# A change to a kernel

A Trainium2 kernel in Tile for eight cores. Each change is traced through the code before it is run; then its result is given, and at the end why.

## The inputs

From the reference program:

~~~python
kernel_name = 'mk_adaln_d1_jaxref_r4_254cea'
~~~

The reference program's inputs, by name, type and shape, before any split over the cores:

~~~text
L0_attn_x: bfloat16 [4, 2048, 256]
L0_attn_qkv_w: bfloat16 [256, 768]
L0_attn_qkv_b: bfloat16 [768]
L0_attn_out_w: bfloat16 [256, 256]
L0_attn_out_b: bfloat16 [256]
L0_ffn_gate_w: bfloat16 [16, 256]
L0_ffn_gate_bias: bfloat16 [16]
L0_ffn_w1: bfloat16 [16, 192, 256]
L0_ffn_w2: bfloat16 [16, 256, 192]
L0_ffn_w3: bfloat16 [16, 192, 256]
L0_ffn_ws1: bfloat16 [192, 256]
L0_ffn_ws2: bfloat16 [256, 192]
L0_ffn_ws3: bfloat16 [192, 256]
L0_c: bfloat16 [4, 256]
L0_wmod: bfloat16 [256, 1536]
~~~

## The kernel

This version passes the check below.

~~~python
import numpy as np
import ml_dtypes
from concourse import mybir
import concourse.bass as bass
BF = mybir.dt.bfloat16
F32 = mybir.dt.float32
I32 = mybir.dt.int32
ACT = mybir.ActivationFunctionType
OP = mybir.AluOpType
AX = mybir.AxisListType
B, T, D = 4, 2048, 256
H, HD = 16, 16
E, I = 16, 192
NCH = 4
MT = 26
FREE = 256
def input_shard_spec():
    ab = ("core_a", "core_b")
    return {"L0_attn_x": (ab, None, None), "L0_c": (ab, None)}
def _tables():
    bf = ml_dtypes.bfloat16
    inv = 1.0 / 10000.0 ** (np.arange(0, HD, 2, dtype=np.float32) / HD)
    fr = np.arange(T, dtype=np.float32)[:, None] * inv[None, :].astype(np.float32)
    rope = np.concatenate([np.sin(fr), np.cos(fr)], -1).astype(np.float32)
    S = rope[:, 0::2].T
    C = rope[:, 1::2].T
    C16 = np.concatenate([C, C], 0)
    S16 = np.concatenate([S, S], 0)
    tab = np.zeros((2, 128, 2, T), np.float32)
    mask = np.zeros((2, 128, 64), np.float32)
    for par in range(2):
        perm = np.concatenate(
            [np.concatenate([t * 128 + par * 64 + np.arange(64), t * 128 + (1 - par) * 64 + np.arange(64)]) for t in range(16)]
        )
        tab[par, :, 0] = np.tile(C16[:, perm], (8, 1))
        tab[par, :, 1] = np.tile(S16[:, perm], (8, 1))
        p = np.arange(64)
        mask[par, :64] = (p[:, None] <= p[None, :]).astype(np.float32)
        mask[par, 64:] = float(par)
    p = np.arange(128)
    cols = np.stack(
        [(p // 16) % 2 == 0, (p // 16) % 2 == 1, p % 32 == 16, p % 32 == 0], 1
    ).astype(np.float32)
    misc = np.zeros((128, 136), np.float32)
    misc[:, :128] = np.eye(128)
    misc[:, 128:136] = (p[:, None] // 16) == np.arange(8)[None, :]
    return tab.astype(bf), mask.astype(bf), cols, misc.astype(bf), np.eye(128, dtype=np.float32)
def kernel(tc, ins, outs):
    nc = tc.nc
    out = outs[0]
    x = ins["L0_attn_x"]
    tab, mask, cols, misc, ident32 = _tables()
    tab_d = nc.inline_tensor(tab, name="ropetab")
    mask_d = nc.inline_tensor(mask, name="masktab")
    cols_d = nc.inline_tensor(cols, name="colstab")
    misc_d = nc.inline_tensor(misc, name="misctab")
    id32_d = nc.inline_tensor(ident32, name="ident32tab")
    idx16 = np.zeros((128, 2, 16), np.int32)
    idx16[:] = 15 - np.arange(16)[None, None, :]
    idx4 = np.zeros((128, 8), np.int32)
    idx4[:] = 3 - (np.arange(8) % 4)[None, :]
    idx_d = nc.inline_tensor(np.concatenate([idx16.reshape(128, 32), idx4], 1), name="idxtab")
    comb_d = [nc.dram_tensor(f"comb_dram{c}", [E, 256], BF) for c in range(NCH)]
    from contextlib import ExitStack
    with ExitStack() as st:
        const = st.enter_context(tc.sbuf_pool(name="const", bufs=1))
        wk = st.enter_context(tc.sbuf_pool(name="wk", bufs=2))
        pp = st.enter_context(tc.sbuf_pool(name="pp", bufs=4))
        rp = st.enter_context(tc.sbuf_pool(name="rp", bufs=8))
        ps_s = st.enter_context(tc.psum_pool(name="ps_s", bufs=2))
        ps_a = st.enter_context(tc.psum_pool(name="ps_a", bufs=1))
        ps_y = st.enter_context(tc.psum_pool(name="ps_y", bufs=1))
        ps_g = st.enter_context(tc.psum_pool(name="ps_g", bufs=2))
        def gu(shape, dt, name):
            return ps_g.tile(shape, dt, name=name, tag="gu")
        pid = nc.sync.partition_id()
        par = nc.sync.snap(pid % 2)
        opar = nc.sync.snap(1 - par)
        def raw(shape, name):
            return rp.tile(shape, BF, name=name, tag="raw")
        xt = [raw([128, 4, D], f"xt{c}") for c in range(NCH)]
        xv = x[:, :, :].rearrange("b (t two i) d -> (b two) i t d", two=2, i=64)
        c_col = const.tile([128, 2], BF, name="c_col")
        nc.scalar.dma_start(out=c_col[:], in_=ins["L0_c"][0, :].rearrange("(k p) -> p k", p=128))
        wqkv = [raw([128, 768], f"wqkv{k}") for k in range(2)]
        wmod = const.tile([128, 2, 1536], BF, name="wmod")
        nc.sync.dma_start(out=xt[0][0:64], in_=xv[bass.ds(par, 1), :, 0:4, :])
        nc.sync.dma_start(out=xt[0][64:128], in_=xv[bass.ds(opar, 1), :, 0:4, :])
        nc.scalar.dma_start(out=wmod[:], in_=ins["L0_wmod"][:, :].rearrange("(k p) n -> p k n", p=128))
        for k in range(2):
            nc.scalar.dma_start(out=wqkv[k][:], in_=ins["L0_attn_qkv_w"][128 * k : 128 * k + 128, :])
        miscs = const.tile([128, 136], BF, name="miscs")
        nc.gpsimd.dma_start(out=miscs[:], in_=misc_d[:, :])
        identb = miscs[:, 0:128]
        colc = const.tile([128, 4], F32, name="colc")
        nc.gpsimd.dma_start(out=colc[:], in_=cols_d[:, :])
        brow = const.tile([1, 768], BF, name="brow")
        nc.gpsimd.dma_start(out=brow[:], in_=ins["L0_attn_qkv_b"][:].rearrange("(o n) -> o n", o=1))
        rtab = const.tile([128, 2, T], BF, name="rtab")
        tv = tab_d[:, :, :, :]
        nc.sync.dma_start(out=rtab[:, :, 0:512], in_=tv[bass.ds(par, 1), :, :, 0:512])
        for c in range(1, NCH):
            nc.sync.dma_start(out=xt[c][0:64], in_=xv[bass.ds(par, 1), :, 4 * c : 4 * c + 4, :])
            nc.sync.dma_start(out=xt[c][64:128], in_=xv[bass.ds(opar, 1), :, 4 * c : 4 * c + 4, :])
        maskt = const.tile([128, 64], BF, name="maskt")
        nc.sync.dma_start(out=maskt[:], in_=mask_d[:, :, :][bass.ds(par, 1), :, :])
        nc.sync.dma_start(out=rtab[:, :, 512:], in_=tv[bass.ds(par, 1), :, :, 512:])
        xo = const.tile([128, 8, D], BF, name="xo")
        xo_v = x[:, :, :].rearrange("b (cq tt two i) d -> (b two) tt i cq d", two=2, i=64, tt=2)
        for tt in range(2):
            nc.sync.dma_start(out=xo[64 * tt : 64 * tt + 64], in_=xo_v[bass.ds(par, 1), tt, :, :, :])
        wo_raw = const.tile([128, 2, D], BF, name="wo_raw")
        nc.gpsimd.dma_start(out=wo_raw[:], in_=ins["L0_attn_out_w"][:, :].rearrange("(k p) n -> p k n", p=128))
        obrow = const.tile([1, D], BF, name="obrow")
        nc.gpsimd.dma_start(out=obrow[:], in_=ins["L0_attn_out_b"][:].rearrange("(o n) -> o n", o=1))
        gw_raw = const.tile([16, D], BF, name="gw_raw")
        nc.gpsimd.dma_start(out=gw_raw[:], in_=ins["L0_ffn_gate_w"][:, :])
        gb16 = const.tile([128, E], BF, name="gb16")
        nc.gpsimd.dma_start(out=gb16[:], in_=ins["L0_ffn_gate_bias"][:].rearrange("(o n) -> o n", o=1).broadcast_to([128, E]))
        id32 = const.tile([128, 128], F32, name="id32")
        nc.gpsimd.dma_start(out=id32[:], in_=id32_d[:, :])
        idxt = const.tile([128, 40], I32, name="idxt")
        nc.gpsimd.dma_start(out=idxt[:], in_=idx_d[:, :])
        KE = const.tile([128, 2, T], BF, name="KE")
        KO = const.tile([128, 2, T], BF, name="KO")
        QE = const.tile([128, 2, 1024], BF, name="QE")
        QO = const.tile([128, 2, 1024], BF, name="QO")
        V = const.tile([128, 16, H, 17], BF, name="V")
        w1T = const.tile([128, 2, MT * 128], BF, name="w1T")
        w3T = const.tile([128, 2, MT * 128], BF, name="w3T")
        w2T = const.tile([128, MT, D], BF, name="w2T")
        nc.gpsimd.memset(V[:, :, :, 16:17], 1.0)
        ones1 = const.tile([1, 128], BF, name="ones1")
        nc.vector.memset(ones1[:], 1.0)
        mhalf = const.tile([128, 16], F32, name="mhalf")
        nc.gpsimd.memset(mhalf[:], -0.5)
        ctan = const.tile([128, 2], F32, name="ctan")
        nc.scalar.activation(ctan[:], c_col[:], ACT.Tanh, scale=0.5)
        csil = const.tile([128, 2], BF, name="csil")
        chalf = const.tile([128, 2], F32, name="chalf")
        nc.vector.tensor_scalar(out=chalf[:], in0=c_col[:], scalar1=0.5, scalar2=None, op0=OP.mult)
        nc.vector.scalar_tensor_tensor(out=csil[:], in0=ctan[:], scalar=1.0, in1=chalf[:], op0=OP.add, op1=OP.mult)
        csb = const.tile([128, 2, 128], BF, name="csb")
        nc.vector.tensor_copy(out=csb[:], in_=csil[:].unsqueeze(2).broadcast_to([128, 2, 128]))
        mps = gu([128, 12], F32, "mps")
        for j in range(12):
            for k in range(2):
                nc.tensor.matmul(mps[:, j : j + 1], lhsT=wmod[:, k, 128 * j : 128 * j + 128], rhs=csil[:, k : k + 1], start=(k == 0), stop=(k == 1))
        modc = const.tile([128, 12], F32, name="modc")
        nc.vector.tensor_copy(out=modc[:], in_=mps[:])
        opc = const.tile([128, 12], F32, name="opc")
        nc.vector.tensor_scalar(out=opc[:], in0=modc[:], scalar1=1.0, scalar2=None, op0=OP.add)
        sab = const.tile([128, 2], BF, name="sab")
        nc.vector.tensor_copy(out=sab[:], in_=modc[:, 0:2])
        Wp = [raw([128, 4, 256], f"Wp{k}") for k in range(2)]
        bp = const.tile([1, 4, 256], BF, name="bp")
        engs = [nc.vector, nc.scalar]
        def perm(dst, src, eng_i):
            s = src.rearrange("p (h j two) -> p h two j", h=H, two=2)
            da = dst[:, 0, :].rearrange("p (h two j) -> p h two j", h=H, two=2)
            db = dst[:, 1, :].rearrange("p (h two j) -> p h two j", h=H, two=2)
            if eng_i == 0:
                nc.vector.tensor_copy(out=da, in_=s)
                nc.vector.tensor_scalar(out=db[:, :, 0, :], in0=s[:, :, 1, :], scalar1=-1.0, scalar2=None, op0=OP.mult)
                nc.vector.tensor_copy(out=db[:, :, 1, :], in_=s[:, :, 0, :])
            else:
                nc.scalar.copy(da, s)
                nc.scalar.mul(db[:, :, 0, :], s[:, :, 1, :], -1.0)
                nc.scalar.copy(db[:, :, 1, :], s[:, :, 0, :])
        for k in range(2):
            for qk in range(2):
                perm(Wp[k][:, 2 * qk : 2 * qk + 2, :], wqkv[k][:, 256 * qk : 256 * qk + 256], k)
        for qk in range(2):
            perm(bp[:, 2 * qk : 2 * qk + 2, :], brow[:, 256 * qk : 256 * qk + 256], qk)
        bps = gu([128, 10], F32, "bps")
        for j in range(10):
            for k in range(2):
                lw = Wp[k][:, j // 2, 128 * (j % 2) : 128 * (j % 2) + 128] if j < 8 else wqkv[k][:, 512 + 128 * (j - 8) : 640 + 128 * (j - 8)]
                nc.tensor.matmul(bps[:, j : j + 1], lhsT=lw, rhs=sab[:, k : k + 1], start=(k == 0), stop=False)
            lb = bp[:, j // 2, 128 * (j % 2) : 128 * (j % 2) + 128] if j < 8 else brow[:, 512 + 128 * (j - 8) : 640 + 128 * (j - 8)]
            nc.tensor.matmul(bps[:, j : j + 1], lhsT=lb, rhs=ones1[:, 0:1], start=False, stop=True)
        bcol = const.tile([128, 10], F32, name="bcol")
        nc.vector.tensor_copy(out=bcol[:], in_=bps[:])
        bvb = const.tile([128, 2], BF, name="bvb")
        nc.vector.tensor_copy(out=bvb[:], in_=bcol[:, 8:10])
        Ws = const.tile([128, 2, 4, 256], BF, name="Ws")
        Wv = const.tile([128, 2, 256], BF, name="Wv")
        for k in range(2):
            nc.vector.tensor_scalar(out=Ws[:, k], in0=Wp[k][:], scalar1=opc[:, 2 + k : 3 + k], scalar2=None, op0=OP.mult)
            nc.vector.tensor_scalar(out=Wv[:, k], in0=wqkv[k][:, 512:768], scalar1=opc[:, 2 + k : 3 + k], scalar2=None, op0=OP.mult)
        eps5 = 1e-5
        def proj(c):
            xn = wk.tile([128, 4, D], BF, name="xn")
            mv = wk.tile([128, 4, 2], F32, name="mv")
            for t in range(4):
                s6 = wk.tile([128, 6], F32, name="s6")
                nc.vector.bn_stats(out=s6[:], in_=xt[c][:, t, :])
                nc.vector.bn_aggr(out=mv[:, t, :], in_=s6[:])
            ve = wk.tile([128, 4], F32, name="ve")
            nc.vector.tensor_scalar(out=ve[:], in0=mv[:, :, 1], scalar1=eps5, scalar2=None, op0=OP.add)
            rs = wk.tile([128, 4], F32, name="rs")
            nc.gpsimd.tensor_tensor(out=rs[:], in0=ve[:], in1=mhalf[:, 0:4], op=OP.pow)
            yield
            for t in range(4):
                nc.vector.tensor_scalar(out=xn[:, t, :], in0=xt[c][:, t, :], scalar1=mv[:, t, 0:1], scalar2=rs[:, t : t + 1], op0=OP.subtract, op1=OP.mult)
            yield
            tp = gu([128, 2, 4, 128], BF, "tp")
            for t in range(4):
                for k in range(2):
                    nc.tensor.transpose(tp[:, k, t, :], xn[:, t, 128 * k : 128 * k + 128], identb)
            cs = slice(512 * c, 512 * c + 512)
            xnT = wk.tile([128, 2, 4, 128], BF, name="xnT")
            nc.vector.tensor_copy(out=xnT[:], in_=tp[:])
            yield
            own = xnT
            rto = rtab[:, :, cs].rearrange("p s (t f) -> p s t f", t=4)
            for g in range(2):
                q1 = gu([128, 2, 4, 64], F32, "q1")
                for ab in range(2):
                    for k in range(2):
                        nc.tensor.matmul(q1[:, ab], lhsT=Ws[:, k, ab, 128 * g : 128 * g + 128], rhs=own[:, k, :, 0:64], start=(k == 0), stop=(k == 1))
                ta = wk.tile([128, 2, 256], BF, name="ta_q")
                for ab in range(2):
                    nc.vector.scalar_tensor_tensor(
                        out=ta[:, ab].rearrange("p (t f) -> p t f", t=4), in0=q1[:, ab], scalar=bcol[:, 2 * ab + g : 2 * ab + g + 1],
                        in1=rto[:, ab, :, 0:64], op0=OP.add, op1=OP.mult)
                qs = wk.tile([128, 256], BF, name="qs")
                nc.vector.tensor_tensor(out=qs[:], in0=ta[:, 0], in1=ta[:, 1], op=OP.add)
                nc.vector.tensor_scalar(out=QE[:, g, 256 * c : 256 * c + 256], in0=qs[:], scalar1=colc[:, 0:1], scalar2=None, op0=OP.mult)
                nc.vector.tensor_scalar(out=QO[:, g, 256 * c : 256 * c + 256], in0=qs[:], scalar1=colc[:, 1:2], scalar2=None, op0=OP.mult)
                yield
                ta = wk.tile([128, 2, 512], BF, name="ta_k")
                for ab in range(2):
                    k1 = gu([128, 512], F32, "k1")
                    for k in range(2):
                        nc.tensor.matmul(k1[:], lhsT=Ws[:, k, 2 + ab, 128 * g : 128 * g + 128], rhs=xnT[:, k].rearrange("p t f -> p (t f)"), start=(k == 0), stop=(k == 1))
                    nc.vector.scalar_tensor_tensor(
                        out=ta[:, ab], in0=k1[:], scalar=bcol[:, 4 + 2 * ab + g : 5 + 2 * ab + g], in1=rtab[:, ab, cs], op0=OP.add, op1=OP.mult)
                    yield
                ks = wk.tile([128, 512], BF, name="ks")
                nc.vector.tensor_tensor(out=ks[:], in0=ta[:, 0], in1=ta[:, 1], op=OP.add)
                nc.vector.tensor_scalar(out=KE[:, g, cs], in0=ks[:], scalar1=colc[:, 0:1], scalar2=colc[:, 2:3], op0=OP.mult, op1=OP.add)
                nc.vector.tensor_scalar(out=KO[:, g, cs], in0=ks[:], scalar1=colc[:, 1:2], scalar2=colc[:, 3:4], op0=OP.mult, op1=OP.add)
                yield
            for t2 in range(2):
                vp = gu([128, 2, 256], F32, "vp")
                for t in range(2):
                    tt = 4 * c + 2 * t2 + t
                    for k in range(2):
                        nc.tensor.matmul(vp[:, t], lhsT=xnT[:, k, 2 * t2 + t, :], rhs=Wv[:, k, :], start=(k == 0), stop=(k == 1))
                    nc.vector.tensor_copy(out=V[:, tt, :, 0:16], in_=vp[:, t].rearrange("p (h d) -> p h d", h=H))
                yield
        gab = const.tile([128, 2, D], F32, name="gab")
        Wo = const.tile([128, 2, D], BF, name="Wo")
        obg = const.tile([1, D], BF, name="obg")
        gwT = const.tile([128, 2, E], F32, name="gwT")
        def wprep_small():
            gp = gu([128, 2, D], F32, "gp")
            for j, off in ((0, 512), (1, 1280)):
                for k in range(2):
                    nc.tensor.matmul(gp[:, j], lhsT=csb[:, k, :], rhs=wmod[:, k, off : off + 256], start=(k == 0), stop=(k == 1))
            sg = wk.tile([128, 2, D], F32, name="sg", tag="yg")
            ag = wk.tile([128, 2, D], F32, name="ag", tag="yg")
            nc.vector.tensor_scalar(out=sg[:], in0=gp[:], scalar1=0.0, scalar2=2.0, op0=OP.is_ge, op1=OP.mult)
            nc.vector.tensor_scalar(out=sg[:], in0=sg[:], scalar1=-1.0, scalar2=None, op0=OP.add)
            nc.vector.tensor_tensor(out=ag[:], in0=sg[:], in1=gp[:], op=OP.mult)
            nc.vector.scalar_tensor_tensor(out=gab[:], in0=ag[:], scalar=0.25, in1=sg[:], op0=OP.max, op1=OP.mult)
            nc.vector.tensor_tensor(out=Wo[:], in0=wo_raw[:], in1=gab[:, 0:1, :].broadcast_to([128, 2, D]), op=OP.mult)
            yield
            op = gu([1, D], F32, "op")
            for k in range(2):
                nc.tensor.matmul(op[:], lhsT=bvb[:, k : k + 1], rhs=wo_raw[:, k, :], start=(k == 0), stop=False)
            nc.tensor.matmul(op[:], lhsT=ones1[:, 0:1], rhs=obrow[:], start=False, stop=True)
            nc.vector.tensor_tensor(out=obg[:], in0=op[:], in1=gab[0:1, 0, :], op=OP.mult)
            gt = gu([128, 2, E], BF, "gt")
            for k in range(2):
                nc.tensor.transpose(gt[:, k, :], gw_raw[:, 128 * k : 128 * k + 128], miscs[0:16, 0:16])
            nc.vector.tensor_copy(out=gwT[:], in_=gt[:])
            yield
        groups = [(0, 6), (6, 6), (12, 6), (18, 6), (24, 2)]
        def load_rows(w, ws, m0, n, name):
            r = raw([128, 6, D], name)
            if m0 < 24:
                nc.gpsimd.dma_start(out=r[:], in_=ins[w][:, :, :].flatten_outer_dims()[128 * m0 : 128 * (m0 + n), :].rearrange("(m p) h -> p m h", p=128))
            else:
                nc.gpsimd.memset(r[64:128, 1, :], 0.0)
                nc.gpsimd.dma_start(out=r[:, 0, :], in_=ins[ws][0:128, :])
                nc.gpsimd.dma_start(out=r[0:64, 1, :], in_=ins[ws][128:192, :])
            return r
        def load_cols(m0, n, name):
            r = raw([128, 2, 768], name)
            if m0 < 24:
                e0 = m0 * 128 // I
                for k in range(2):
                    nc.gpsimd.dma_start(
                        out=r[:, k, :].rearrange("p (e i) -> p e i", i=I),
                        in_=ins["L0_ffn_w2"][e0 : e0 + 4, 128 * k : 128 * k + 128, :].rearrange("e p i -> p e i"))
            else:
                nc.gpsimd.memset(r[:, :, I:256], 0.0)
                for k in range(2):
                    nc.gpsimd.dma_start(out=r[:, k, 0:I], in_=ins["L0_ffn_ws2"][128 * k : 128 * k + 128, :])
            return r
        def wprep():
            for m0, n in groups:
                r1 = load_rows("L0_ffn_w1", "L0_ffn_ws1", m0, n, "r1")
                r3 = load_rows("L0_ffn_w3", "L0_ffn_ws3", m0, n, "r3")
                r2 = load_cols(m0, n, "r2")
                for h in range(0, n, 3):
                    hn = min(3, n - h)
                    for dst, r in ((w1T, r1), (w3T, r3)):
                        tp = gu([128, 2, 3, 128], BF, "tp")
                        for i in range(hn):
                            for k in range(2):
                                nc.tensor.transpose(tp[:, k, i, :], r[:, h + i, 128 * k : 128 * k + 128], identb)
                        nc.vector.tensor_copy(out=dst[:, :, 128 * (m0 + h) : 128 * (m0 + h + hn)].rearrange("p k (i f) -> p k i f", i=hn), in_=tp[:, :, 0:hn, :])
                        yield
                    tp = gu([128, 3, 2, 128], BF, "tp")
                    for i in range(hn):
                        for k in range(2):
                            nc.tensor.transpose(tp[:, i, k, :], r2[:, k, 128 * (h + i) : 128 * (h + i) + 128], identb)
                    src = tp[:, 0:hn].rearrange("p i k f -> p i (k f)")
                    if m0 < 24:
                        nc.vector.tensor_copy(out=w2T[:, m0 + h : m0 + h + hn, :], in_=src)
                    else:
                        nc.vector.tensor_scalar(out=w2T[:, m0 + h : m0 + h + hn, :], in0=src, scalar1=0.5, scalar2=None, op0=OP.mult)
                    yield
        attn_t = {}
        def attn_units(c):
            units = []
            for g in range(2):
                for par_h, KX, QX in ((0, KE, QE), (1, KO, QO)):
                    for r0 in (0, 2):
                        hs = [(r0, 2 * r0 + par_h), (r0 + 1, 2 * (r0 + 1) + par_h)]
                        first = par_h == 0 and r0 == 0
                        last = par_h == 1 and r0 == 2
                        for kt in range(0, 4 * c, 2):
                            units.append((g, KX, QX, hs, "full", kt, first and kt == 0, False))
                        units.append((g, KX, QX, hs, "d02", 4 * c, first and c == 0, False))
                        units.append((g, KX, QX, hs, "d13", 4 * c, False, last))
            return units
        def emit_S(c, u):
            g, KX, QX, hs, kind, kt, _, _ = u
            s = ps_s.tile([128, 2, 512], F32, name="st", tag="st")
            q0 = 256 * c
            if kind == "full":
                segs = [(kt, 0, 0, 256), (kt + 1, 256, 0, 256)]
            elif kind == "d02":
                segs = [(kt, 0, 0, 256), (kt + 2, 256, 128, 128)]
            else:
                segs = [(kt + 1, 0, 64, 192), (kt + 3, 192, 192, 64)]
            for k, o, q, n in segs:
                for i, (r, _) in enumerate(hs):
                    nc.tensor.matmul(
                        s[:, i, o : o + n], lhsT=KX[32 * r : 32 * r + 32, g, 128 * k : 128 * k + 128],
                        rhs=QX[32 * r : 32 * r + 32, g, q0 + q : q0 + q + n], start=True, stop=True, skip_group_check=True)
            return s
        def emit_exp(c, u, s):
            kind = u[4]
            if kind == "full":
                p = pp.tile([128, 2, 512], BF, name="pt", tag="pt")
                nc.scalar.activation(p[:], s[:], ACT.Exp, scale=0.25)
            elif kind == "d02":
                p = pp.tile([128, 2, 512], BF, name="pt", tag="pt")
                nc.scalar.activation(p[:, :, 0:384], s[:, :, 0:384], ACT.Exp, scale=0.25)
                m = p[:, :, 0:384].rearrange("p h (a b) -> p h a b", a=3)[:, :, 0:3:2, 0:64]
                nc.vector.tensor_tensor(out=m, in0=m, in1=maskt[:].unsqueeze(1).unsqueeze(1).broadcast_to([128, 2, 2, 64]), op=OP.mult)
            else:
                p = pp.tile([128, 2, 512], BF, name="pt", tag="pt")
                nc.scalar.activation(p[:, :, 0:256], s[:, :, 0:256], ACT.Exp, scale=0.25)
                m = p[:, :, 0:256].rearrange("p h (a b) -> p h a b", a=4)[:, :, 0:4:3, :]
                nc.vector.tensor_tensor(out=m, in0=m, in1=maskt[:].unsqueeze(1).unsqueeze(1).broadcast_to([128, 2, 2, 64]), op=OP.mult)
            return p
        acc_t = {}
        def emit_AV(c, u, p):
            g, KX, QX, hs, kind, kt, first, last = u
            if first:
                acc_t[0] = ps_a.tile([128, 2, 8, 17], F32, name="acc", tag="acc")
            acc = acc_t[0]
            if kind == "full":
                ops = [(kt + j, qb, 0, 256 * j + 128 * qb) for j in range(2) for qb in range(2)]
            elif kind == "d02":
                ops = [(kt, 0, 0, 0), (kt, 1, 0, 128), (kt + 2, 1, 0, 256)]
            else:
                ops = [(kt + 1, 0, 64, 0), (kt + 1, 1, 0, 64), (kt + 3, 1, 64, 192)]
            nops = len(ops) * 2
            n = 0
            for i, (_, hh) in enumerate(hs):
                for t, qb, p0, o in ops:
                    nc.tensor.matmul(
                        acc[p0:128, qb, hh, :], lhsT=p[:, i, o : o + 128 - p0], rhs=V[:, t, 8 * g + hh, :],
                        start=(first and n == 0), stop=(last and n == nops - 1), skip_group_check=True)
                    n += 1
            if last:
                if g == 0:
                    attn_t[c] = wk.tile([128, 2, D], BF, name="attn")
                rec = wk.tile([128, 2, 8], F32, name="rec")
                nc.vector.reciprocal(out=rec[:], in_=acc[:, :, :, 16])
                nc.vector.tensor_tensor(
                    out=attn_t[c][:, :, 128 * g : 128 * g + 128].rearrange("p q (h d) -> p q h d", h=8), in0=acc[:, :, :, 0:16],
                    in1=rec[:].unsqueeze(3).broadcast_to([128, 2, 8, 16]), op=OP.mult)
        x1_t, h2T_t, cb_t = {}, {}, {}
        mt = lambda name, shape=[128, 32], dt=F32: wk.tile(shape, dt, name=name)
        def post(c):
            at = attn_t[c]
            aT = wk.tile([128, 2, 2, 128], BF, name="aT")
            tp = gu([128, 2, 2, 128], BF, "tp")
            for k in range(2):
                for qb in range(2):
                    nc.tensor.transpose(tp[:, k, qb, :], at[:, qb, 128 * k : 128 * k + 128], identb)
            nc.vector.tensor_copy(out=aT[:], in_=tp[:])
            yield
            pj = gu([128, 2, D], F32, "pj")
            for qb in range(2):
                for k in range(2):
                    nc.tensor.matmul(pj[:, qb], lhsT=aT[:, k, qb, :], rhs=Wo[:, k, :], start=(k == 0), stop=False)
                nc.tensor.matmul(pj[:, qb], lhsT=ones1[:], rhs=obg[:], start=False, stop=True)
            x1 = wk.tile([128, 2, D], F32, name="x1", bufs=3)
            x1_t[c] = x1
            nc.vector.tensor_tensor(out=x1[:], in0=pj[:], in1=xo[:, 2 * c : 2 * c + 2, :], op=OP.add)
            mv = mt("mv2", [128, 2, 2])
            for qb in range(2):
                s6 = mt("s62", [128, 6])
                nc.vector.bn_stats(out=s6[:], in_=x1[:, qb, :])
                nc.vector.bn_aggr(out=mv[:, qb, :], in_=s6[:])
            ve = mt("ve2", [128, 2])
            nc.vector.tensor_scalar(out=ve[:], in0=mv[:, :, 1], scalar1=eps5, scalar2=None, op0=OP.add)
            rs = mt("rs2", [128, 2])
            nc.gpsimd.tensor_tensor(out=rs[:], in0=ve[:], in1=mhalf[:, 0:2], op=OP.pow)
            yield
            h2 = wk.tile([128, 2, D], F32, name="h2", bufs=1)
            for qb in range(2):
                nc.vector.tensor_scalar(out=h2[:, qb, :], in0=x1[:, qb, :], scalar1=mv[:, qb, 0:1], scalar2=rs[:, qb : qb + 1], op0=OP.subtract, op1=OP.mult)
            yield
            tf = gu([128, 2, 2, 128], F32, "tf")
            for k in range(2):
                for qb in range(2):
                    nc.tensor.transpose(tf[:, k, qb, :], h2[:, qb, 128 * k : 128 * k + 128], id32[:])
            h2f = wk.tile([128, 2, 256], F32, name="h2f", bufs=1)
            h2T = wk.tile([128, 2, 256], BF, name="h2T", bufs=3)
            h2T_t[c] = h2T
            for k in range(2):
                nc.vector.tensor_scalar(
                    out=h2f[:, k, :], in0=tf[:, k].rearrange("p a b -> p (a b)"), scalar1=opc[:, 8 + k : 9 + k], scalar2=modc[:, 6 + k : 7 + k], op0=OP.mult, op1=OP.add)
            nc.vector.tensor_copy(out=h2T[:], in_=h2f[:])
            yield
            lg = gu([128, 2, E], F32, "lg")
            for qb in range(2):
                for k in range(2):
                    nc.tensor.matmul(lg[:, qb], lhsT=h2f[:, k, 128 * qb : 128 * qb + 128], rhs=gwT[:, k, :], start=(k == 0), stop=(k == 1))
            th = mt("th", [128, 2, E])
            nc.scalar.activation(th[:], lg[:], ACT.Tanh, scale=0.5)
            yield
            v = nc.vector
            sc = mt("sc", [128, 2, E])
            v.tensor_scalar(out=sc[:], in0=th[:], scalar1=0.5, scalar2=0.5, op0=OP.mult, op1=OP.add)
            sb = mt("sb", [128, 8, 4])
            v.tensor_tensor(out=sb[:].rearrange("p (q a) b -> p q (a b)", q=2), in0=sc[:], in1=gb16[:].unsqueeze(1).broadcast_to([128, 2, E]), op=OP.add)
            def keyed(src, n, bits, code, name):
                k1 = mt(name + "k1", [128, n], I32)
                v.tensor_scalar(out=k1[:], in0=src.bitcast(I32), scalar1=31, scalar2=bits, op0=OP.arith_shift_right, op1=OP.bitwise_and)
                v.tensor_tensor(out=k1[:], in0=k1[:], in1=code, op=OP.bitwise_xor)
                k2 = mt(name + "k2", [128, n], I32)
                v.tensor_scalar(out=k2[:], in0=src.bitcast(I32), scalar1=-1 - bits, scalar2=None, op0=OP.bitwise_and)
                k3 = mt(name + "k3", [128, n], I32)
                v.tensor_tensor(out=k3[:], in0=k2[:], in1=k1[:], op=OP.bitwise_or)
                return k3[:].bitcast(F32)
            sbp = sb[:].rearrange("p g (a b) -> p g a b", b=2)
            mx = mt("mx", [128, 8, 2])
            sm = mt("sm", [128, 8, 2])
            v.tensor_tensor(out=mx[:], in0=sbp[:, :, :, 0], in1=sbp[:, :, :, 1], op=OP.max)
            v.tensor_tensor(out=sm[:], in0=sbp[:, :, :, 0], in1=sbp[:, :, :, 1], op=OP.add)
            t1 = mt("t1", [128, 8])
            t2 = mt("t2", [128, 8])
            gs = mt("gs", [128, 8])
            v.tensor_tensor(out=t1[:], in0=mx[:, :, 0], in1=mx[:, :, 1], op=OP.add)
            v.tensor_tensor(out=t2[:], in0=sm[:, :, 0], in1=sm[:, :, 1], op=OP.max)
            v.tensor_tensor(out=gs[:], in0=t1[:], in1=t2[:], op=OP.max)
            gk = keyed(gs[:], 8, 3, idxt[:, 32:40], "g").rearrange("p (q a b) -> p q a b", q=2, a=2)
            gmx = mt("gmx", [128, 2, 2])
            gmn = mt("gmn", [128, 2, 2])
            v.tensor_tensor(out=gmx[:], in0=gk[:, :, :, 0], in1=gk[:, :, :, 1], op=OP.max)
            v.tensor_tensor(out=gmn[:], in0=gk[:, :, :, 0], in1=gk[:, :, :, 1], op=OP.min)
            u1 = mt("u1", [128, 2])
            u2 = mt("u2", [128, 2])
            v.tensor_tensor(out=u1[:], in0=gmx[:, :, 0], in1=gmx[:, :, 1], op=OP.min)
            v.tensor_tensor(out=u2[:], in0=gmn[:, :, 0], in1=gmn[:, :, 1], op=OP.max)
            sec = mt("sec", [128, 2])
            v.tensor_tensor(out=sec[:], in0=u1[:], in1=u2[:], op=OP.max)
            em = mt("em", [128, 8])
            v.tensor_tensor(out=em[:].rearrange("p (q a) -> p q a", q=2), in0=gk.rearrange("p q a b -> p q (a b)"), in1=sec[:].unsqueeze(2).broadcast_to([128, 2, 4]), op=OP.is_ge)
            pen = mt("pen", [128, 8])
            v.tensor_scalar(out=pen[:], in0=em[:], scalar1=-1.0, scalar2=1e30, op0=OP.add, op1=OP.mult)
            yield
            ek = keyed(sb[:].rearrange("p g e -> p (g e)"), 32, 15, idxt[:, 0:32], "e").rearrange("p (g e) -> p g e", e=4)
            mm = mt("mm", [128, 8, 4])
            v.tensor_tensor(out=mm[:], in0=ek, in1=em[:].unsqueeze(2).broadcast_to([128, 8, 4]), op=OP.mult)
            v.tensor_tensor(out=mm[:], in0=mm[:], in1=pen[:].unsqueeze(2).broadcast_to([128, 8, 4]), op=OP.add)
            m8 = mt("m8", [128, 2, 8])
            mmq = mm[:].rearrange("p (q a) e -> p q (a e)", q=2)
            for qb in range(2):
                v.max(out=m8[:, qb, :], in_=mmq[:, qb, :])
            sl = mt("sl", [128, 2, E])
            v.tensor_tensor(out=sl[:], in0=mmq, in1=m8[:, :, 3:4].broadcast_to([128, 2, E]), op=OP.is_ge)
            v.tensor_tensor(out=sl[:], in0=sl[:], in1=sc[:], op=OP.mult)
            ws = mt("wsum", [128, 2])
            v.tensor_reduce(out=ws[:], in_=sl[:], axis=AX.X, op=OP.add)
            v.tensor_scalar(out=ws[:], in0=ws[:], scalar1=1e-20, scalar2=None, op0=OP.add)
            wr = mt("wr", [128, 2])
            v.reciprocal(out=wr[:], in_=ws[:])
            cm = wk.tile([128, 2, E], BF, name="cm")
            for qb in range(2):
                v.tensor_scalar(out=cm[:, qb, :], in0=sl[:, qb, :], scalar1=wr[:, qb : qb + 1], scalar2=1.25, op0=OP.mult, op1=OP.mult)
            yield
            ct = gu([16, 2, 128], BF, "ct")
            for qb in range(2):
                nc.tensor.transpose(ct[:, qb, :], cm[:, qb, :], identb)
            cT = wk.tile([16, 256], BF, name="cT")
            nc.vector.tensor_copy(out=cT[:].rearrange("p (q f) -> p q f", q=2), in_=ct[:])
            nc.sync.dma_start(out=comb_d[c][:, :], in_=cT[:])
            cv = comb_d[c][:, :].rearrange("(j two) (o f) -> two o j f", two=2, o=1)
            cb_t[c] = []
            for j0 in range(0, 8, 2):
                cb = raw([128, 6, 256], "cb")
                cb_t[c].append(cb)
                cbv = cb[:].rearrange("p (j m) f -> p m j f", m=3)
                js = slice(j0, j0 + 2)
                nc.sync.dma_start(out=cbv[:, 0], in_=cv[0][:, js].broadcast_to([128, 2, 256]))
                nc.sync.dma_start(out=cbv[0:64, 1], in_=cv[0][:, js].broadcast_to([64, 2, 256]))
                nc.sync.dma_start(out=cbv[64:128, 1], in_=cv[1][:, js].broadcast_to([64, 2, 256]))
                nc.sync.dma_start(out=cbv[:, 2], in_=cv[1][:, js].broadcast_to([128, 2, 256]))
            yield
        order = [24, 25] + list(range(24))
        def moe(c):
            h2T = h2T_t[c]
            y = ps_y.tile([128, 2, D], F32, name="y", tag="y")
            for n, m in enumerate(order):
                b = gu([128, 2, 256], F32, "gub")
                for j, w in ((0, w1T), (1, w3T)):
                    for k in range(2):
                        nc.tensor.matmul(b[:, j], lhsT=w[:, k, 128 * m : 128 * m + 128], rhs=h2T[:, k, :], start=(k == 0), stop=(k == 1))
                t = wk.tile([128, 256], F32, name="tm", bufs=3)
                nc.scalar.activation(t[:], b[:, 0], ACT.Tanh, scale=0.5)
                a = wk.tile([128, 256], BF, name="am", bufs=3)
                nc.vector.scalar_tensor_tensor(out=a[:], in0=t[:], scalar=1.0, in1=b[:, 0], op0=OP.add, op1=OP.mult)
                hh = wk.tile([128, 256], BF, name="hm", bufs=3)
                nc.vector.tensor_tensor(out=hh[:], in0=a[:], in1=b[:, 1], op=OP.mult)
                if m < 24:
                    h3 = wk.tile([128, 256], BF, name="hc", bufs=3)
                    nc.vector.tensor_tensor(out=h3[:], in0=hh[:], in1=cb_t[c][m // 6][:, m % 6, :], op=OP.mult)
                else:
                    h3 = hh
                for qb in range(2):
                    nc.tensor.matmul(y[:, qb], lhsT=h3[:, 128 * qb : 128 * qb + 128], rhs=w2T[:, m, :],
                                     start=(n == 0 and qb == 0), stop=(n == MT - 1 and qb == 1), skip_group_check=True)
                yield
            yg = wk.tile([128, 2, D], F32, name="yg")
            nc.vector.tensor_tensor(out=yg[:], in0=y[:], in1=gab[:, 1:2, :].broadcast_to([128, 2, D]), op=OP.mult)
            mine = wk.tile([128, 2, D], BF, name="mine", bufs=2)
            nc.vector.tensor_tensor(out=mine[:], in0=yg[:], in1=x1_t[c][:], op=OP.add)
            every = wk.tile([128, 8, 2, D], BF, name="every", bufs=1)
            with tc.collective(replica_groups=[list(range(8))], shared_outs=[every[:]], sems=1) as cc:
                inc = cc.remote_dma_broadcast_einops(every[:], mine[:], remote_sem=cc.sems[0], repeat="R p q f -> S p R q f")
                cc.wait_inc(cc.sems[0], inc, acquire=[every[:]])
            for r in range(8):
                ov = out[r // 2].rearrange("(cq tt two i) d -> two tt i cq d", two=2, i=64, tt=2)
                for tt in range(2):
                    nc.sync.dma_start(out=ov[r % 2, tt, :, 2 * c : 2 * c + 2, :], in_=every[64 * tt : 64 * tt + 64, r, :, :])
            yield
        def drain(gens):
            for g in gens:
                for _ in g:
                    pass
        def chain(gens):
            for g in gens:
                yield from g
        def attention(c, bgs, nbg):
            units = attn_units(c)
            n = len(units)
            bg = chain(bgs)
            done = 0.0
            S = {0: emit_S(c, units[0])}
            P = {}
            for i in range(n):
                if i + 1 < n:
                    S[i + 1] = emit_S(c, units[i + 1])
                P[i] = emit_exp(c, units[i], S.pop(i))
                if i >= 1:
                    emit_AV(c, units[i - 1], P.pop(i - 1))
                while done < (i + 1) * nbg / n:
                    next(bg, None)
                    done += 1
            emit_AV(c, units[n - 1], P.pop(n - 1))
            for _ in bg:
                pass
        drain([proj(0)])
        attention(0, [proj(1)], 14)
        attention(1, [proj(2), wprep_small(), wprep(), post(0)], 14 + 2 + 21 + 8)
        attention(2, [proj(3), post(1), moe(0)], 14 + 8 + 27)
        attention(3, [post(2), moe(1), moe(2)], 8 + 54)
        drain([post(3), moe(3)])
~~~

## The check

Each version is built for the chip and then run in the instruction-level simulator with its race detector on. The run must end, and the outputs must be finite and agree with the reference within bounds. A version can fail by a data race, a semaphore race, a deadlock, NaN or inf, wrong values, a read of memory that it has not written, or a refusal by the build. The simulator fills memory that was never written with NaN and refuses most reads of bytes that still belong to an earlier tile. Tile gives a tile its slot at its first write; tiles of one tag take their slots in the order in which the code first writes them, while other ready work may be reordered; a deadlock over slots is found when the kernel is built.

## Change 1, to the kernel above

~~~diff
--- before.py
+++ after.py
@@ -27,6 +27,7 @@
     C16 = np.concatenate([C, C], 0)
     S16 = np.concatenate([S, S], 0)
     tab = np.zeros((2, 128, 2, T), np.float32)
+    big = 3.0e38
     mask = np.zeros((2, 128, 64), np.float32)
     for par in range(2):
         perm = np.concatenate(
@@ -35,8 +36,8 @@
         tab[par, :, 0] = np.tile(C16[:, perm], (8, 1))
         tab[par, :, 1] = np.tile(S16[:, perm], (8, 1))
         p = np.arange(64)
-        mask[par, :64] = (p[:, None] <= p[None, :]).astype(np.float32)
-        mask[par, 64:] = float(par)
+        mask[par, :64] = big * (p[:, None] <= p[None, :])
+        mask[par, 64:] = big * par
     p = np.arange(128)
     cols = np.stack(
         [(p // 16) % 2 == 0, (p // 16) % 2 == 1, p % 32 == 16, p % 32 == 0], 1
@@ -363,12 +364,12 @@
                 p = pp.tile([128, 2, 512], BF, name="pt", tag="pt")
                 nc.scalar.activation(p[:, :, 0:384], s[:, :, 0:384], ACT.Exp, scale=0.25)
                 m = p[:, :, 0:384].rearrange("p h (a b) -> p h a b", a=3)[:, :, 0:3:2, 0:64]
-                nc.vector.tensor_tensor(out=m, in0=m, in1=maskt[:].unsqueeze(1).unsqueeze(1).broadcast_to([128, 2, 2, 64]), op=OP.mult)
+                nc.gpsimd.tensor_tensor(out=m, in0=m, in1=maskt[:].unsqueeze(1).unsqueeze(1).broadcast_to([128, 2, 2, 64]), op=OP.min)
             else:
                 p = pp.tile([128, 2, 512], BF, name="pt", tag="pt")
                 nc.scalar.activation(p[:, :, 0:256], s[:, :, 0:256], ACT.Exp, scale=0.25)
                 m = p[:, :, 0:256].rearrange("p h (a b) -> p h a b", a=4)[:, :, 0:4:3, :]
-                nc.vector.tensor_tensor(out=m, in0=m, in1=maskt[:].unsqueeze(1).unsqueeze(1).broadcast_to([128, 2, 2, 64]), op=OP.mult)
+                nc.gpsimd.tensor_tensor(out=m, in0=m, in1=maskt[:].unsqueeze(1).unsqueeze(1).broadcast_to([128, 2, 2, 64]), op=OP.min)
             return p
         acc_t = {}
         def emit_AV(c, u, p):
@@ -532,26 +533,35 @@
         order = [24, 25] + list(range(24))
         def moe(c):
             h2T = h2T_t[c]
-            y = ps_y.tile([128, 2, D], F32, name="y", tag="y")
-            for n, m in enumerate(order):
-                b = gu([128, 2, 256], F32, "gub")
-                for j, w in ((0, w1T), (1, w3T)):
-                    for k in range(2):
-                        nc.tensor.matmul(b[:, j], lhsT=w[:, k, 128 * m : 128 * m + 128], rhs=h2T[:, k, :], start=(k == 0), stop=(k == 1))
-                t = wk.tile([128, 256], F32, name="tm", bufs=3)
-                nc.scalar.activation(t[:], b[:, 0], ACT.Tanh, scale=0.5)
-                a = wk.tile([128, 256], BF, name="am", bufs=3)
-                nc.vector.scalar_tensor_tensor(out=a[:], in0=t[:], scalar=1.0, in1=b[:, 0], op0=OP.add, op1=OP.mult)
-                hh = wk.tile([128, 256], BF, name="hm", bufs=3)
-                nc.vector.tensor_tensor(out=hh[:], in0=a[:], in1=b[:, 1], op=OP.mult)
-                if m < 24:
-                    h3 = wk.tile([128, 256], BF, name="hc", bufs=3)
-                    nc.vector.tensor_tensor(out=h3[:], in0=hh[:], in1=cb_t[c][m // 6][:, m % 6, :], op=OP.mult)
-                else:
-                    h3 = hh
-                for qb in range(2):
-                    nc.tensor.matmul(y[:, qb], lhsT=h3[:, 128 * qb : 128 * qb + 128], rhs=w2T[:, m, :],
-                                     start=(n == 0 and qb == 0), stop=(n == MT - 1 and qb == 1), skip_group_check=True)
+            y = None
+            B, H3 = {}, {}
+            for n in range(MT + 2):
+                if n < MT:
+                    m = order[n]
+                    b = gu([128, 2, 256], F32, "gub")
+                    for j, w in ((0, w1T), (1, w3T)):
+                        for k in range(2):
+                            nc.tensor.matmul(b[:, j], lhsT=w[:, k, 128 * m : 128 * m + 128], rhs=h2T[:, k, :], start=(k == 0), stop=(k == 1))
+                    t = wk.tile([128, 256], F32, name="tm", bufs=3)
+                    nc.scalar.activation(t[:], b[:, 0], ACT.Tanh, scale=0.5)
+                    a = wk.tile([128, 256], BF, name="am", bufs=3)
+                    nc.vector.tensor_tensor(out=a[:], in0=b[:, 0], in1=b[:, 1], op=OP.mult)
+                    h3 = wk.tile([128, 256], BF, name="hc", bufs=4)
+                    if m < 24:
+                        hh = wk.tile([128, 256], BF, name="hm", bufs=3)
+                        nc.gpsimd.scalar_tensor_tensor(out=hh[:], in0=t[:], scalar=1.0, in1=cb_t[c][m // 6][:, m % 6, :], op0=OP.add, op1=OP.mult)
+                        nc.vector.tensor_tensor(out=h3[:], in0=a[:], in1=hh[:], op=OP.mult)
+                    else:
+                        nc.vector.scalar_tensor_tensor(out=h3[:], in0=t[:], scalar=1.0, in1=a[:], op0=OP.add, op1=OP.mult)
+                    H3[n] = h3
+                if n >= 2:
+                    m = order[n - 2]
+                    if y is None:
+                        y = ps_y.tile([128, 2, D], F32, name="y", tag="y")
+                    h3 = H3.pop(n - 2)
+                    for qb in range(2):
+                        nc.tensor.matmul(y[:, qb], lhsT=h3[:, 128 * qb : 128 * qb + 128], rhs=w2T[:, m, :],
+                                         start=(n == 2 and qb == 0), stop=(n == MT + 1 and qb == 1), skip_group_check=True)
                 yield
             yg = wk.tile([128, 2, D], F32, name="yg")
             nc.vector.tensor_tensor(out=yg[:], in0=y[:], in1=gab[:, 1:2, :].broadcast_to([128, 2, D]), op=OP.mult)
@@ -573,28 +583,52 @@
         def chain(gens):
             for g in gens:
                 yield from g
-        def attention(c, bgs, nbg):
-            units = attn_units(c)
-            n = len(units)
-            bg = chain(bgs)
-            done = 0.0
-            S = {0: emit_S(c, units[0])}
+        class Stream:
+            def __init__(self, gens, start, end, steps):
+                self.g, self.start, self.end, self.steps, self.done = chain(gens), start, end, steps, 0
+            def run(self, i):
+                if i < self.start:
+                    return
+                want = self.steps if i + 1 >= self.end else self.steps * (i + 1 - self.start) / (self.end - self.start)
+                while self.done < want:
+                    self.done += 1
+                    next(self.g, None)
+                if i + 1 >= self.end:
+                    for _ in self.g:
+                        pass
+        drain([proj(0)])
+        units = []
+        base = []
+        for c in range(NCH):
+            base.append(len(units))
+            units += [(c,) + u for u in attn_units(c)]
+        n = len(units)
+        nu = [16, 32, 48, 64]
+        NP, NM = 14, MT + 3
+        streams = [
+            Stream([proj(1)], 0, base[1] - 2, NP),
+            Stream([proj(2), wprep_small(), wprep()], base[1], base[2] - 2, NP + 2 + 21),
+            Stream([post(0)], base[1] + 4, base[2] - 2, 8),
+            Stream([proj(3)], base[2], base[2] + 24, NP),
+            Stream([post(1)], base[2] + 4, base[2] + 20, 8),
+            Stream([moe(0)], base[2] + 8, base[3], NM),
+            Stream([post(2)], base[3] + 4, base[3] + 24, 8),
+            Stream([moe(1), moe(2)], base[3], n, 2 * NM),
+        ]
+        with tc.manual_schedule(engines={mybir.EngineType.PE}):
+            S = {0: emit_S(0, units[0][1:])}
             P = {}
             for i in range(n):
+                c, u = units[i][0], units[i][1:]
+                P[i] = emit_exp(c, u, S.pop(i))
+                late = i >= 1 and units[i - 1][7]
+                if i >= 1 and not late:
+                    emit_AV(units[i - 1][0], units[i - 1][1:], P.pop(i - 1))
                 if i + 1 < n:
-                    S[i + 1] = emit_S(c, units[i + 1])
-                P[i] = emit_exp(c, units[i], S.pop(i))
-                if i >= 1:
-                    emit_AV(c, units[i - 1], P.pop(i - 1))
-                while done < (i + 1) * nbg / n:
-                    next(bg, None)
-                    done += 1
-            emit_AV(c, units[n - 1], P.pop(n - 1))
-            for _ in bg:
-                pass
-        drain([proj(0)])
-        attention(0, [proj(1)], 14)
-        attention(1, [proj(2), wprep_small(), wprep(), post(0)], 14 + 2 + 21 + 8)
-        attention(2, [proj(3), post(1), moe(0)], 14 + 8 + 27)
-        attention(3, [post(2), moe(1), moe(2)], 8 + 54)
+                    S[i + 1] = emit_S(units[i + 1][0], units[i + 1][1:])
+                for st_ in streams:
+                    st_.run(i)
+                if late:
+                    emit_AV(units[i - 1][0], units[i - 1][1:], P.pop(i - 1))
+            emit_AV(units[n - 1][0], units[n - 1][1:], P.pop(n - 1))
         drain([post(3), moe(3)])
~~~

### Trace

1. Hunks in order.
 - `_tables`: the mask values 1/0 become `big`/0 (3.0e38), through `mask_d` into `maskt` in BF.
 - `emit_exp`: the two masking multiplies move from `nc.vector` with `OP.mult` to `nc.gpsimd` with `OP.min`, on `p` (tag `pt`, 4 slots) and `maskt`.
 - `moe`: a two-stage software pipeline. `y` is created at n == 2, `hc` gets 4 slots, the product is reassociated, and one operation moves to `nc.gpsimd`.
 - Driver: four `attention` calls become one loop over 160 units. A `Stream` class paces the generators, PE is put under `manual_schedule`, and the AV of a `last` unit is emitted after the streams.

2. Mask. Does `big` survive BF? The largest finite bf16 is about 3.39e38, so 3.0e38 stays finite, and `tab`/`mask` are float32 before the cast. `big * par` is 0 or 3.0e38. The scores are exponentials, hence not negative: min(p, 0) = 0 and min(p, 3e38) = p. That matches multiplying by 0 or 1.

3. The engine move. `p` and `maskt` are both SBUF (`pp` is not a PSUM pool), so the Trainium skill's PSUM page, which bars GpSimd from PSUM, is not touched. The view has three free dims, 2×2×64, as before. `m` is both in0 and out with identical addresses, and each partition stays with one core. The following AV reads `p` on PE, and the ordering comes from the traced tile dependency. Nothing fails here.

4. `moe` arithmetic. The old product was (t+1)·b0·b1·cb. The new one is a = b0·b1, hh = (t+1)·cb, h3 = a·hh, which is the same. For m ≥ 24, h3 = (t+1)·a. But `nc.vector.tensor_tensor(out=a[:], in0=b[:, 0], in1=b[:, 1], ...)` takes two tensor inputs from PSUM: `b` is a `gu` tile. The Trainium skill's PSUM page states that a VectorE instruction may take at most one tensor input from PSUM, and that with two the second is read as zeros without an error. Old code: `a` had t (SBUF) and b0 (PSUM), and `hh` had a (SBUF) and b1 (PSUM), so one each. This is a real breach: on the chip a would be 0. Whether the builder refuses it or the simulator models it is not in the printed lines. It is a candidate for H or F.

5. `moe` loop counts. n runs 0..27. n = 0 and 1 only produce. n = 2 produces order[2] and consumes H3[0] with start at qb 0. n = 27 consumes H3[25], and stop is at n == MT+1 = 27. At most three h3 tiles are live at a consume, against 4 slots. There are 28 yields and a final one, matching NM = 29. This closes.

6. Driver counts. `attn_units(c)` gives 8·(2c+2): 16, 32, 48, 64. So base = 0, 16, 48, 96 and n = 160. Stream 0 ends at 14, so proj(1) is drained at i = 13, before S[16] is emitted at i = 15. Stream 1 ends at 46 and is drained at i = 45, before S[48] at i = 47. Stream 3 ends at 72 and proj(3) is needed by S[96] at i = 95. Keys, queries and V are in time.

7. Late AV. Unit 15 is `last`. At i = 16 its AV comes after the streams, and at i = 17 AV(16), with `first`, creates the next `acc`. The single `acc` slot is released by the reciprocal and multiply traced earlier. attn_t[0] is complete at i = 16, and post(0) starts at i = 20. For c = 1, unit 47 is finished at i = 48 and post(1) starts at 52. For c = 2, unit 95 is finished at i = 96 and post(2) starts at 100. Those orders hold.

8. Does post(0) find its weights written? Before, `[proj(2), wprep_small(), wprep(), post(0)]` was one chain, so wprep_small always preceded post(0). Now post(0) has its own stream: `Stream([post(0)], base[1] + 4, base[2] - 2, 8)`, that is start 20, end 46. Stream 1 is start 16, end 46, steps 14+2+21 = 37.
 - proj's yields: 3 at the head, 4 for each of two g, 2 for t2, 13 in all. The 14th `next` on stream 1 enters wprep_small and writes `gab` and `Wo`; the 15th writes `obg` and `gwT`.
 - post(0)'s first `next` does the transposes into `aT`. Its second `next` emits the `pj` matmuls with `rhs=Wo[:, k, :]` and `rhs=obg[:]`.
 - i = 20: post's want = 8·1/26 = 0.31, done 1. i = 21: 0.62. i = 22: 0.92. i = 23: 8·4/26 = 1.23, so the second `next` runs.
 - Stream 1 at i = 23: want = 37·8/30 = 9.87, done 10. It is still inside proj(2).
 - The 14th `next` needs want above 13: 37·(i−15)/30 > 13 gives i = 26. The 15th gives i = 27.
 So the code reads `Wo` and `obg` at i = 23, while their only writers are traced at i = 26 and 27.

9. Could another writer or the scheduler rescue this? `Wo = const.tile(...)` and `obg = const.tile(...)` are only declared before that; the sole writes are `nc.vector.tensor_tensor(out=Wo[:], ...)` and `nc.vector.tensor_tensor(out=obg[:], ...)` in wprep_small. Tile derives dependencies in traced order, so the later write becomes a write after the read, not its source. The slot is given at the first write, so at the read the tile has none. The same PE order is also pinned by `manual_schedule`. The read is of bytes never written, on every schedule.

10. Remaining consumers. post(0)'s router matmul with `gwT` is its fifth `next`: 8·(i−19)/26 > 4 at i = 33, after 27. moe(0) starts at 56, after wprep drains at 45, so w1T, w3T, w2T and `gab` are written.

11. `raw` slots, 8 in all. post(0)'s four `cb` are first written near i = 42, with xt3 still held until proj(3), which leaves three for r1, r3, r2. That sums to 8 and no more. post(1)'s `cb` come at i = 66, after proj(3) has read xt3 in its second step; 4 + 4 fit. post(2)'s come at i = 117, after moe(0) ended by i = 95. No slot cycle shows from these counts.

12. `nc.gpsimd.scalar_tensor_tensor` on t and cb has only SBUF operands; whether GpSimd accepts this form the Trainium skill does not say.

13. Weighing. The early read of `Wo` and `obg` in step 8 is certain, and it is met while tracing or at the first execution of post(0), before any `moe` instruction runs. The two-PSUM-input multiply in step 4 is second: a refusal by the build could precede it, but no printed line shows such a check. The forecast is a read of memory never written.

Verdict before the run: it reads memory that it has not written, or goes out of bounds (chance of passing: 4 in 100).

### Result

The version was refused by the build.

~~~text
AssertionError: tensor_tensor on nc.gpsimd: min with in0 dt.bfloat16, in1 dt.bfloat16 and out dt.bfloat16 has no Pool-engine datapath: with a floating-point out the Pool engine runs only pow, or add, subtract and mult on floating-point inputs (neuron-cc: NCC_IBIR766 "the Pool engine only supports pow/add/subtract/mult for float TensorTensor", or NCC_IXCG966 / NCC_IXCG083 when in0 is a 32- or 64-bit integer); use nc.vector.tensor_tensor
~~~

## Trying a fix

The message names `min` with in0, in1 and out all bfloat16 on nc.gpsimd: for a floating-point out, Pool runs only pow, add, subtract and mult. Both masking lines of `emit_exp` issue it, on `p` and `maskt`, each BF. Step 3 checked memory, shape and ordering, but not the operation. The change set this off by pairing the move to Pool with `OP.min`. The repair keeps Pool and needs a permitted operation with the same result: `OP.mult`, with `big = 1.0` so that the mask is 0 or 1. Moving back to VectorE would undo the move. The patch also mends the holding steps 4 and 8: each VectorE product in `moe` takes one PSUM input, and post(0) starts at i = 28, after wprep_small's second `next` at i = 27.

~~~diff
--- before.py
+++ after.py
@@ -28,5 +28,5 @@
     S16 = np.concatenate([S, S], 0)
     tab = np.zeros((2, 128, 2, T), np.float32)
-    big = 3.0e38
+    big = 1.0
     mask = np.zeros((2, 128, 64), np.float32)
     for par in range(2):
@@ -365,10 +365,10 @@
                 nc.scalar.activation(p[:, :, 0:384], s[:, :, 0:384], ACT.Exp, scale=0.25)
                 m = p[:, :, 0:384].rearrange("p h (a b) -> p h a b", a=3)[:, :, 0:3:2, 0:64]
-                nc.gpsimd.tensor_tensor(out=m, in0=m, in1=maskt[:].unsqueeze(1).unsqueeze(1).broadcast_to([128, 2, 2, 64]), op=OP.min)
+                nc.gpsimd.tensor_tensor(out=m, in0=m, in1=maskt[:].unsqueeze(1).unsqueeze(1).broadcast_to([128, 2, 2, 64]), op=OP.mult)
             else:
                 p = pp.tile([128, 2, 512], BF, name="pt", tag="pt")
                 nc.scalar.activation(p[:, :, 0:256], s[:, :, 0:256], ACT.Exp, scale=0.25)
                 m = p[:, :, 0:256].rearrange("p h (a b) -> p h a b", a=4)[:, :, 0:4:3, :]
-                nc.gpsimd.tensor_tensor(out=m, in0=m, in1=maskt[:].unsqueeze(1).unsqueeze(1).broadcast_to([128, 2, 2, 64]), op=OP.min)
+                nc.gpsimd.tensor_tensor(out=m, in0=m, in1=maskt[:].unsqueeze(1).unsqueeze(1).broadcast_to([128, 2, 2, 64]), op=OP.mult)
             return p
         acc_t = {}
@@ -546,12 +546,12 @@
                     nc.scalar.activation(t[:], b[:, 0], ACT.Tanh, scale=0.5)
                     a = wk.tile([128, 256], BF, name="am", bufs=3)
-                    nc.vector.tensor_tensor(out=a[:], in0=b[:, 0], in1=b[:, 1], op=OP.mult)
                     h3 = wk.tile([128, 256], BF, name="hc", bufs=4)
                     if m < 24:
                         hh = wk.tile([128, 256], BF, name="hm", bufs=3)
                         nc.gpsimd.scalar_tensor_tensor(out=hh[:], in0=t[:], scalar=1.0, in1=cb_t[c][m // 6][:, m % 6, :], op0=OP.add, op1=OP.mult)
-                        nc.vector.tensor_tensor(out=h3[:], in0=a[:], in1=hh[:], op=OP.mult)
+                        nc.vector.tensor_tensor(out=a[:], in0=hh[:], in1=b[:, 0], op=OP.mult)
                     else:
-                        nc.vector.scalar_tensor_tensor(out=h3[:], in0=t[:], scalar=1.0, in1=a[:], op0=OP.add, op1=OP.mult)
+                        nc.vector.scalar_tensor_tensor(out=a[:], in0=t[:], scalar=1.0, in1=b[:, 0], op0=OP.add, op1=OP.mult)
+                    nc.vector.tensor_tensor(out=h3[:], in0=a[:], in1=b[:, 1], op=OP.mult)
                     H3[n] = h3
                 if n >= 2:
@@ -609,5 +609,5 @@
             Stream([proj(1)], 0, base[1] - 2, NP),
             Stream([proj(2), wprep_small(), wprep()], base[1], base[2] - 2, NP + 2 + 21),
-            Stream([post(0)], base[1] + 4, base[2] - 2, 8),
+            Stream([post(0)], base[1] + 12, base[2] - 2, 8),
             Stream([proj(3)], base[2], base[2] + 24, NP),
             Stream([post(1)], base[2] + 4, base[2] + 20, 8),
~~~

Pool is given mult on floating-point inputs, which the message permits, and the 0/1 mask gives the old values. Each VectorE product reads PSUM once. post(0) reads `Wo` and `obg` at i = 30, after their writes at i = 26 and 27. Its `cb` tiles come at i = 43, still within eight `raw` slots. Open risks are whether Pool accepts `scalar_tensor_tensor` and whether the pinned PE order meets a slot cycle. A pass is somewhat likelier than not. Chance of passing: 62 in 100.

The patched version was refused by the build.

~~~text
ValueError: I-1978: Engine Pool is invalid for TensorScalarPtr instruction. Must be DVE. A scalar_tensor_tensor runs only on the Vector engine (DVE), and the compiler refuses the program. Use nc.vector.scalar_tensor_tensor
~~~

### A second try, on top of the first

The first try's refusal is gone: `min` on Pool no longer appears, and a fault that it hid now shows. The message says that `scalar_tensor_tensor` runs only on DVE. Change 1 put one on Pool, for `hh` in `moe` when m < 24, computing (t+1)·cb. It is the only `nc.gpsimd.scalar_tensor_tensor` printed; step 12 had left its legality open. The repair has to put the add on VectorE while each VectorE instruction reads one PSUM tensor. VectorE forms a = (t+1)·b0 for every m. Pool then forms hh = a·cb with a plain floating-point mult, and VectorE forms h3 = hh·b1. For m ≥ 24, `hh` is `a`. This keeps one operation on Pool and two on VectorE for m < 24, where merely renaming the engine would put all three on VectorE.

~~~diff
--- before.py
+++ after.py
@@ -546,12 +546,12 @@
                     nc.scalar.activation(t[:], b[:, 0], ACT.Tanh, scale=0.5)
                     a = wk.tile([128, 256], BF, name="am", bufs=3)
+                    nc.vector.scalar_tensor_tensor(out=a[:], in0=t[:], scalar=1.0, in1=b[:, 0], op0=OP.add, op1=OP.mult)
                     h3 = wk.tile([128, 256], BF, name="hc", bufs=4)
                     if m < 24:
                         hh = wk.tile([128, 256], BF, name="hm", bufs=3)
-                        nc.gpsimd.scalar_tensor_tensor(out=hh[:], in0=t[:], scalar=1.0, in1=cb_t[c][m // 6][:, m % 6, :], op0=OP.add, op1=OP.mult)
-                        nc.vector.tensor_tensor(out=a[:], in0=hh[:], in1=b[:, 0], op=OP.mult)
+                        nc.gpsimd.tensor_tensor(out=hh[:], in0=a[:], in1=cb_t[c][m // 6][:, m % 6, :], op=OP.mult)
                     else:
-                        nc.vector.scalar_tensor_tensor(out=a[:], in0=t[:], scalar=1.0, in1=b[:, 0], op0=OP.add, op1=OP.mult)
-                    nc.vector.tensor_tensor(out=h3[:], in0=a[:], in1=b[:, 1], op=OP.mult)
+                        hh = a
+                    nc.vector.tensor_tensor(out=h3[:], in0=hh[:], in1=b[:, 1], op=OP.mult)
                     H3[n] = h3
                 if n >= 2:
~~~

Pool now runs only tensor_tensor mult and pow beside its memsets and DMAs, and the product (t+1)·b0·cb·b1 is unchanged. `a` lives until Pool or VectorE has read it, with 3 slots; `hc` keeps 4 slots against at most three live tiles. The remaining risk is a slot deadlock or an order fault under the pinned PE order, which no run has reached yet. The recounted streams show none, so a pass is likelier than not. Chance of passing: 74 in 100.

The patched version passed the check.

The run confirms that the set of mends passes; no hunk was tested alone, and the patched version was not run on a chip. The patch cures both refused instructions. It gives up `min` with the large mask, which `nc.vector` would have kept, a `moe` product independent of the tanh, and an earlier start of post(0). "The repair has to put the add on VectorE" is too strong: the first message permits a floating-point add on Pool.

## Why change 1 failed

Two rules decide the case, and both come from the messages. With a floating-point out, Pool runs a TensorTensor only for pow, or for add, subtract and mult on floating-point inputs; operands in SBUF do not make `min` legal there. A `scalar_tensor_tensor` has no place on Pool at all.

Before the change neither rule was tested. Masking was a multiply on `nc.vector`, the `scalar_tensor_tensor` in `moe` was on `nc.vector` too, and the only `tensor_tensor` calls on `nc.gpsimd` used `OP.pow`.

The masking instruction is met first. `attn_units(0)` has no "full" units, so `units[0]` is "d02", and `emit_exp` issues it at i = 0, after `drain([proj(0)])`. That this branch raised is likely. The instruction in `moe` comes at i = 56 or later, so the first refusal hid the second.

On a chip. The build refuses this version, so no program exists and nothing reaches a chip.

The trace in hindsight. Step 3 went wrong. It checked memory space, aliasing and core split, and closed with "Nothing fails here." It never checked `OP.min` against what Pool runs. The printed code gave a warning: its only other GpSimd `tensor_tensor` calls use `OP.pow`, while every other `OP.min` and `OP.max` is on `nc.vector`. Step 12 raised the right question for `scalar_tensor_tensor` and left it open; the second run answered it with a refusal.

Step 13 misranked: emission at i = 0 precedes the `Wo` read at i = 23 and `moe` at i = 56.

Step 1 and step 7 misread `late`. The loop stores `(c,) + u`, so `units[i - 1][7]` is `first`, and `last` is at index 8. The AV emitted after the streams is that of a `first` unit, such as unit 16 at i = 17. AV(15) at i = 16 comes before the streams. Step 7's conclusion that each `post` starts after its `attn_t` is complete still holds.

The total of 37 in step 8 sets the pace but is not the number of yields: `wprep` has 27, not 21, and the rest is drained at i = 45. The deciding counts of step 8 hold on recount (13 yields in `proj`; i = 23 against 26 and 27), and so does step 4. No run showed how either would fail. The patched version has neither: post(0) starts at i = 28, and each VectorE product in `moe` reads one PSUM tensor.

To carry over. When an elementwise instruction is moved to GpSimd, check the instruction form, the operation and the dtypes against what Pool runs, not only its memories; here a floating-point `tensor_tensor` allows pow, add, subtract and mult, `min` is refused, and `scalar_tensor_tensor` is refused whatever its operations.
